# A change to a kernel

A Trainium2 kernel in raw Bass. Each change is traced through the code before it is run; then its result is given, and at the end why.

## The inputs

The reference program's inputs, by name, type and shape:

~~~text
x: float32 [128, 32, 256]
ctx_1024: float32 [128, 257, 256]
L0_xattn_Wq: float32 [256, 256]
L0_xattn_bq: float32 [256]
L0_xattn_Wk: float32 [256, 256]
L0_xattn_bk: float32 [256]
L0_xattn_Wv: float32 [256, 256]
L0_xattn_bv: float32 [256]
L0_attn_Wq: float32 [128, 256]
L0_attn_bq: float32 [128]
L0_attn_Wk: float32 [128, 256]
L0_attn_bk: float32 [128]
L0_attn_Wv: float32 [128, 256]
L0_attn_bv: float32 [128]
L0_attn_Wo: float32 [256, 128]
L0_attn_bo: float32 [256]
L0_ffn_w1: float32 [1024, 256]
L0_ffn_w2: float32 [256, 1024]
L1_xattn_wq: float32 [16, 16, 16]
L1_xattn_bq: float32 [16, 16]
L1_xattn_wk: float32 [16, 16, 16]
L1_xattn_bk: float32 [16, 16]
L1_xattn_wv: float32 [16, 16, 16]
L1_xattn_bv: float32 [16, 16]
L1_xattn_wo: float32 [256, 256]
L1_xattn_bo: float32 [256]
L1_attn_Wq: float32 [256, 256]
L1_attn_bq: float32 [256]
L1_attn_Wk: float32 [256, 256]
L1_attn_bk: float32 [256]
L1_attn_Wv: float32 [256, 256]
L1_attn_bv: float32 [256]
L1_ffn_router_w: float32 [8, 256]
L1_ffn_w1: float32 [8, 256, 1024]
L1_ffn_w2: float32 [8, 1024, 256]
~~~

## The kernel

This version passes the check below. Parts that the changes do not touch are left out, as marked.

~~~python
from contextlib import ExitStack
import numpy as np
import concourse.bass as bass
from concourse import mybir
F32 = mybir.dt.float32
BF16 = mybir.dt.bfloat16
U32 = mybir.dt.uint32
I32 = mybir.dt.int32
ALU = mybir.AluOpType
ACT = mybir.ActivationFunctionType
AX = mybir.AxisListType.X
P = 128
S = 32
NB = P // S
D = 256
H = D // P
# ... lines 17 to 19 left out
HEADS = 16
DH = D // HEADS
RG = 4
HG = 2
GD = HG * DH
OWN = RG * DH
HS = HG * S
FF = 1024
FK = FF // P
EXP = 8
TOPK = 2
# ... lines 31 to 37 stand in the diff
ROWS = ["x0_bv", "a0_bo", "x1_bo", "a1_bv"]
COLS = ["x1_bq", "x1_bv", "a1_bq"]
class Signal:
    def __init__(self, handle, per):
        self.handle, self.per = handle, per
    def at(self, r, k):
        return r * self.per + k
def most_blocks(tokens):
    return (tokens * TOPK + EXP * (P - 1)) // P
def build(nc, t_in, out):
    tiles = t_in["x"].shape[0]
# ... lines 49 to 56 left out
    with top:
# ... lines 58 to 65 left out
        const, at = {}, 0
# ... lines 67 to 69 left out
        ident = const["ident"]
# ... lines 71 to 100 left out
        self.handle, self.names = handle, names
    def at(self, tile, name):
        return tile * len(self.names) + self.names.index(name) + 1
# ... lines 104 to 114 left out
def W(eng, s, t, k):
    eng.wait_ge(s.handle, s.at(t, k))
class Routing:
    def __init__(self, sb, sem, tiles):
        self.tiles = tiles
# ... lines 120 to 150 left out
def count_on_tensor(nc, pe, r, const, g, b, total):
    mm = nc.tensor.matmul
# ... lines 153 to 162 left out
        i = nc.tensor.matmul(b[0:1, k * P:(k + 1) * P], r.tab[:, k:k + 1], const["ident"][:], start=True, stop=True)
    i.then_inc(r.tab_ps, 1)
class RoutingOnVector:
    def __init__(self, nc, dve, r, const, cap, counts, logits_ok=None):
        self.v_, self.dve, self.r, self.const, self.cap, self.counts, self.logits_ok = nc.vector, dve, r, const, cap, counts, logits_ok
    def clear(self):
        r, v_ = self.r, self.v_
# ... lines 170 to 178 left out
        r, v_, dve = self.r, self.v_, self.dve
# ... lines 180 to 183 left out
        r, v_, dve = self.r, self.v_, self.dve
# ... lines 185 to 187 left out
        r, v_, dve = self.r, self.v_, self.dve
# ... lines 189 to 191 left out
        r, v_, dve = self.r, self.v_, self.dve
# ... lines 193 to 195 left out
        r, v_, dve = self.r, self.v_, self.dve
# ... lines 197 to 199 left out
        r, v_, dve = self.r, self.v_, self.dve
# ... lines 201 to 203 left out
        r, v_, dve = self.r, self.v_, self.dve
# ... lines 205 to 207 left out
        r, v_, dve = self.r, self.v_, self.dve
# ... lines 209 to 211 left out
        r, v_, dve = self.r, self.v_, self.dve
# ... lines 213 to 215 left out
        r, v_, dve = self.r, self.v_, self.dve
# ... lines 217 to 219 left out
        r, v_, dve = self.r, self.v_, self.dve
# ... lines 221 to 223 left out
        r, v_, dve = self.r, self.v_, self.dve
# ... lines 225 to 230 left out
        r, v_, dve = self.r, self.v_, self.dve
# ... lines 232 to 234 left out
        r, v_, dve = self.r, self.v_, self.dve
# ... lines 236 to 238 left out
        r, v_, dve = self.r, self.v_, self.dve
# ... lines 240 to 242 left out
        r, v_, dve = self.r, self.v_, self.dve
# ... lines 244 to 247 left out
        r, v_, dve = self.r, self.v_, self.dve
# ... lines 249 to 252 left out
        r, v_, dve = self.r, self.v_, self.dve
# ... lines 254 to 256 left out
        r, v_, dve = self.r, self.v_, self.dve
# ... lines 258 to 260 left out
        r, v_, dve = self.r, self.v_, self.dve
# ... lines 262 to 264 left out
        r, v_, dve = self.r, self.v_, self.dve
# ... lines 266 to 268 left out
        r, v_, dve = self.r, self.v_, self.dve
# ... lines 270 to 272 left out
        r, v_, dve = self.r, self.v_, self.dve
# ... lines 274 to 276 left out
        r, v_, dve = self.r, self.v_, self.dve
# ... lines 278 to 280 left out
        r, v_, dve = self.r, self.v_, self.dve
# ... lines 282 to 284 left out
        r, v_, dve = self.r, self.v_, self.dve
# ... lines 286 to 288 left out
        r, v_, dve = self.r, self.v_, self.dve
# ... lines 290 to 292 left out
        r, v_, dve = self.r, self.v_, self.dve
# ... lines 294 to 304 left out
        r, v_, dve = self.r, self.v_, self.dve
# ... lines 306 to 309 left out
        r, v_, dve, const = self.r, self.v_, self.dve, self.const
# ... lines 311 to 379 left out
        r, v_, dve = self.r, self.v_, self.dve
# ... lines 381 to 383 left out
def stack_phase(nc, first, t_in, const, logits, ps, constants, consts_loaded, zero, contexts, w2, w2_in, table, table_in, tab_i, places, places_in, rt,
                xnorm, out, tiles, cap, sem, sig, sb, sb_loop):
    ident = const["ident"]
# ... lines 387 to 422 left out
    ATT = ("cross0", "self0", "self1")
    qT = {n: sb(f"{n}_qT", [P, H, P]) for n in ("cross0", "self0", "query1")}
# ... lines 425 to 427 left out
    masked = {n: small(n, "masked", P) for n in ATT[1:]}
# ... lines 429 to 432 left out
    probT = {n: sb(f"{n}_probT", [P, KT if n == "cross0" else 1, P]) for n in ATT}
# ... lines 434 to 440 left out
    xb3, x5, xn5 = [[both[:, q, :] for q in (0, 1)] for both in (xb3_both, x5_both, xn5_both)]
    x3, x4 = sb("x3", [P, D]), sb("x4", [P, D])
    xb = {n: small(n, "x_bias", D) for n in ATT}
    qblk = [sb(f"query_blocks{q}", [P, H, NB, HG, S]) for q in (0, 1)]
    outT_both = sb("x1_outT", [P, 2, H, P])
# ... lines 446 to 454 stand in the diff
    p1_both, p1T_both = sb_loop("x1_prob", [P, 2, RG, KEYS]), sb_loop("x1_probT", [P, 2, RG, KT, P])
# ... lines 456 to 486 left out
    act_s = {n: Steps(sem("scalar_" + n), v) for n, v in {
        "cross0": ["normT", "q", "probs", "probsT", "attT"],
        "self0": ["normT", "qkv", "probs", "probsT", "attT"],
        "ffn_in": ["inT"],
        "ffn": ["gelu0", "gelu1", "hiddenT"],
        "query1": ["normT", "q"],
        "self1": ["normT", "v", "probs", "probsT"],
        "router": ["normT"]}.items()}
    dve_s = {n: Steps(sem("vector_" + n), v) for n, v in {
        "cross0": ["max", "inv", "att", "x"],
        "self0": ["masked", "max", "inv", "scaled", "x"],
        "ffn_in": QUANT,
        "ffn": QUANT + ["x"],
        "self1_in": ["x"],
        "self1": ["q", "masked", "max", "inv", "x5"],
        "router": ["logits"]}.items()}
    mom_s = {n: Steps(sem("vector_moments_" + n), ["stats", "moments"]) for n in LN_OF}
    norm_s = {n: Steps(sem("vector_norm_" + n), ["norm"]) for n in LN_OF}
    rstd_s = {n: Steps(sem("pool_rstd_" + n), ["var", "rstd"]) for n in LN_OF}
    bias_s = {n: Steps(sem("pool_bias_" + n), ["x_bias"]) for n in ("cross0", "self0", "query1", "self1")}
    blocks_s = Steps(sem("pool_query_blocks"), ["blocks"])
    def unit_sig(name, per=1):
# ... lines 509 to 517 stand in the diff
    def group_at(s, turn):
# ... lines 519 to 528 left out
                    yield first + i
# ... lines 530 to 537 stand in the diff
    def W_if(eng, t, s, k):
        if 0 <= t < tiles:
            W(eng, s, t, k)
    def W_bank(eng, *before):
        for t, *readers in before:
            if 0 <= t < tiles:
                for s, k in readers:
                    W(eng, s, t, k)
                return
    def unit_before(t, u, d):
        return (t, u - d) if u >= d else (t - 1, u - d + NB)
    def halves(ap):
        return ap[:, 0:H * P].rearrange("p (h t) -> p h t", h=H)
    CLOSING = {"s1_v_scores": 2, "s1_probs_T": 2, "s1_values": 2, "s1_out": 1, "s1_norm_T": 1, "ro_norm_T": 3, "s1_q": 1, "s1_qT": 2, "s1_masked": 2, "s1_inv": 2, "ro_norm": 3, "s1_x5": 2,
               "s1_x": 1, "s1_moments": 1, "ro_moments": 2, "s1_norm": 1, "s1_v": 2, "s1_probs": 2, "s1_bias": 2, "ro_rstd": 3, "s1_rstd": 1, "ro_logits": 4,
# ... lines 553 to 559 stand in the diff
    def tensor_steps(pe):
        mm = nc.tensor.matmul
        tr = nc.tensor.transpose
        def product(out, pairs):
# ... lines 564 to 566 left out
        def product_in_halves(out, pairs):
# ... lines 568 to 584 stand in the diff
                W_bank(pe, (t + 4, (act_s["cross0"], "probs")), (t - 1, (dve_s["self1"], "x5")), (t - 2, (dve_s["self1"], "x5")))
# ... lines 586 to 589 left out
        def W_counts(t):
# ... lines 591 to 595 left out
        def s1_out(t):
            W(pe, f1_ok, t, NB)
            W_bank(pe, (t - 1, (act_s["self1"], "probsT")))
            product_in_halves(bank(B["s1_out"])[:, 0:D], [(outT[t % 2][:, k, :], x1_W[:, k, :]) for k in range(H)]).then_inc(pe_s["self1"].handle, 1)
        def s1_norm_T(t):
# ... lines 601 to 605 left out
        def s1_q(t):
# ... lines 607 to 610 left out
        def s1_v_scores(t):
            W(pe, dve_s["self1"], t, "q")
            W_counts(t)
            W_bank(pe, (t + 3, (act_s["ffn"], "gelu1")), (t + 2, (act_s["query1"], "q")), (t - 1, (dve_s["self1"], "x5")))
            product(bank(B["s1_v_scores"])[:, 0:D], [(xnT["self1"][:, k, :], full["a1_Wv"][:, k, :]) for k in range(H)])
# ... lines 616 to 626 stand in the diff
            W_bank(pe, (t + 3, (o1_ok, 2)), (t + 2, (o1_ok, 3)), (t - 1, (act_s["router"], "normT")))
# ... lines 628 to 630 left out
        def ro_logits(t):
# ... lines 632 to 638 stand in the diff
            v_.bn_stats(st6[part][:], src).then_inc(mom_s[part].handle, 1)
# ... lines 640 to 642 left out
        def normalise(part, t, src, dst):
            W(dve, rstd_s[part], t, "rstd")
            v_.tensor_scalar(dst, src, mv[part][:, 0:1], rstd[part][:], ALU.subtract, ALU.mult).then_inc(norm_s[part].handle, 1)
        def masked_max(part, t, src, scale, mask):
            v_.scalar_tensor_tensor(masked[part][:], src, scale, mask[:], ALU.mult, ALU.add).then_inc(dve_s[part].handle, 1)
            W(dve, dve_s[part], t, "masked")
            v_.tensor_reduce(nmax[part][:], masked[part][:], AX, ALU.max, negate=True).then_inc(dve_s[part].handle, 1)
        def inverse_sum(part, t):
            W(dve, act_s[part], t, "probs")
# ... lines 652 to 666 stand in the diff
            v_.tensor_tensor(x4[:], bank(B["s1_out"])[:, 0:D], xb3[t % 2][:], ALU.add).then_inc(dve_s["self1_in"].handle, 1)
        def s1_moments(t):
            W(dve, dve_s["self1_in"], t, "x")
            moments("self1", t, x4[:])
        def s1_norm(t):
            normalise("self1", t, x4[:], xn["self1"][:])
        def s1_qT(t):
            W(dve, pe_s["self1"], t, "q")
            v_.tensor_tensor(q1T[:], halves(bank(B["s1_q"])), a1_c[:].unsqueeze(2).broadcast_to([P, H, P]), ALU.add).then_inc(dve_s["self1"].handle, 1)
        def s1_masked(t):
            W(dve, act_s["self1"], t, "v")
            masked_max("self1", t, bank(B["s1_v_scores"])[:, D:D + P], float(D) ** -0.5, const["band"])
        def s1_inv(t):
            inverse_sum("self1", t)
        def s1_x5(t):
# ... lines 682 to 686 left out
            v_.scalar_tensor_tensor(x5[q][:], bank(B["s1_values"])[:, 0:D], rinv["self1"][:], xb["self1"][:], ALU.mult, ALU.add).then_inc(dve_s["self1"].handle, 1)
        def ro_moments(t):
            W(dve, dve_s["self1"], t, "x5")
            moments("router", t, x5[t % 2][:])
        def ro_norm(t):
            dve.wait_ge(n_saved[t % 2], (t - t % 2) * 8 + 16)
            normalise("router", t, x5[t % 2][:], xn5[t % 2][:])
# ... lines 694 to 700 stand in the diff
            W(act, pe_s["self1"], t, "normT")
            A(xnT["self1"][:], halves(bank(B["s1_norm_T"])), ACT.Copy).then_inc(act_s["self1"].handle, 1)
        def s1_v(t):
            W(act, pe_s["self1"], t, "v_scores")
            A(val["self1"][:], bank(B["s1_v_scores"])[:, 0:D], ACT.Copy).then_inc(act_s["self1"].handle, 1)
        def s1_probs(t):
            W(act, dve_s["self1"], t, "max")
            A(prob["self1"][:], masked["self1"][:], ACT.Exp, bias=nmax["self1"][:], accum_out=rsum["self1"][:]).then_inc(act_s["self1"].handle, 1)
        def s1_probs_T(t):
            W(act, pe_s["self1"], t, "probsT")
            A(probT["self1"][:, 0, :], bank(B["s1_probs_T"])[:, 0:P], ACT.Copy).then_inc(act_s["self1"].handle, 1)
        def ro_norm_T(t):
            W(act, pe_s["router"], t, "normT")
            A(xnT["router"][:], halves(bank(B["ro_norm_T"])), ACT.Copy).then_inc(act_s["router"].handle, 1)
        return s1_norm_T, s1_v, s1_probs, s1_probs_T, ro_norm_T
    def gpsimd_steps(pool):
        tt = nc.gpsimd.tensor_tensor
        def inverse_std(part, t):
            W(pool, mom_s[part], t, "moments")
            tt(ve[part][:], mv[part][:, 1:2], eps[:], ALU.add).then_inc(rstd_s[part].handle, 1)
            W(pool, rstd_s[part], t, "var")
            tt(rstd[part][:], ve[part][:], minus_half[:], ALU.pow).then_inc(rstd_s[part].handle, 1)
        def plus_bias(part, dst, src, name):
            tt(dst[:], src[:], rows[name][:], ALU.add).then_inc(bias_s[part].handle, 1)
        def s1_rstd(t):
            inverse_std("self1", t)
        def s1_bias(t):
            W(pool, dve_s["self1_in"], t, "x")
            W_if(pool, t - 1, dve_s["self1"], "x5")
# ... lines 730 to 736 stand in the diff
            sp.dma_start(out[t], x5[t % 2][:]).then_inc(x_saved[t % 2], 16)
        def save_norm(t):
# ... lines 739 to 745 stand in the diff
            for q in (0, 1):
# ... lines 747 to 749 left out
    with nc.Block() as block:
        @block.sync
        def _(sp):
# ... lines 753 to 759 left out
            def load_batch(t, m, b):
                sp.dma_start(cT[m][:, b], t_in["cT"][t, :, b]).then_inc(c_in[m], 16)
                sp.dma_start(cn[m][:, b], t_in["cn"][t, :, b]).then_inc(c_in[m], 16)
                if b == NB - 1:
                    sp.dma_start(lastk[m], t_in["lastk"][t].rearrange("p (b d) -> p b d", b=NB)).then_inc(c_in[m], 16)
            def load_context(t, m):
                sp.dma_start(cT[m], t_in["cT"][t]).then_inc(c_in[m], 16)
                sp.dma_start(cn[m], t_in["cn"][t]).then_inc(c_in[m], 16)
                sp.dma_start(lastk[m], t_in["lastk"][t].rearrange("p (b d) -> p b d", b=NB)).then_inc(c_in[m], 16)
            def next_x(t):
                if t + RING < tiles:
                    W(sp, dve_s["cross0"], t, "x")
# ... lines 772 to 778 stand in the diff
            save_x, save_norm, load_w2, saved = sync_steps(sp)
# ... lines 780 to 826 left out
        def _(pe):
            mm = nc.tensor.matmul
# ... lines 829 to 845 left out
            def setup_scales():
                pe.wait_ge(su_q, 3)
                mm(ps[:, 2, 2 * D - 2:2 * D], const["ones"][:], fw_abs[:], start=True, stop=True).then_inc(su_mm, 1)
            def setup_folds():
# ... lines 850 to 863 left out
                pe.wait_ge(su_cp, 1)
# ... lines 865 to 871 stand in the diff
                for h in range(H):
                    i = tr(bank(B["c0_norm_T"])[:, h * P:(h + 1) * P], xn["cross0"][:, h * P:(h + 1) * P], ident[:])
                i.then_inc(pe_s["cross0"].handle, 1)
            def c0_q(t):
# ... lines 876 to 881 left out
            def c0_scores(t):
                if t == 0:
                    keep_busy(1)
# ... lines 885 to 891 stand in the diff
                        i = mm(bank(B["c0_scores"])[b * S:(b + 1) * S, 0:KEYS], qT["cross0"][:, k, b * S:(b + 1) * S], cT[m][:, b, k, :], start=k == 0, stop=k == H - 1)
# ... lines 893 to 903 left out
            def c0_values(t):
# ... lines 905 to 911 left out
            def c0_att_T(t):
# ... lines 913 to 918 left out
            def c0_out(t):
# ... lines 920 to 925 left out
            def s0_norm_T(t):
# ... lines 927 to 949 left out
            def s0_out(t):
                W(pe, act_s["self0"], t, "attT")
                mm(bank(B["s0_out"])[:, 0:D], attT["self0"][:, 0, :], a0_woT[:], start=True, stop=True).then_inc(pe_s["self0"].handle, 1)
            def ff_in_T(t):
# ... lines 954 to 960 left out
            def ff_up0(t):
# ... lines 962 to 966 left out
            def ff_up1(t):
# ... lines 968 to 978 left out
            def q1_norm_T(t):
# ... lines 980 to 985 left out
            def q1_q(t):
# ... lines 987 to 992 left out
            def unit_scores(t, u):
                if u == 0:
                    W(pe, blocks_s, t, "blocks")
                last = unit_before(t, u, 1)
# ... lines 997 to 1008 left out
            def values_of(t, u, b):
# ... lines 1010 to 1016 left out
                i.then_inc(v1_ps.handle, 1)
            def unit_values(t, u):
# ... lines 1019 to 1029 stand in the diff
                at(s + 1, ff_hidden_T)
                at(s - 4, ro_logits)
# ... lines 1032 to 1037 left out
                at(s, unit_probs_T, 2, 0)
                route_counts(s - 1)
# ... lines 1040 to 1046 stand in the diff
                at(s + 3, c0_values)
                at(s, unit_values, 1)
# ... lines 1049 to 1054 left out
                at(s + 3, c0_out)
# ... lines 1056 to 1075 stand in the diff
                at(s, s1_out)
# ... lines 1077 to 1080 left out
        def _(act):
            A = nc.scalar.activation
            nc.scalar.dma_start(fw_raw[0].rearrange("p (h f) -> p h f", h=H), t_in["f1"].rearrange("(h p) f -> p h f", p=P)).then_inc(fw_in, 16)
            nc.scalar.dma_start(fw_raw[1].rearrange("p (k d) -> p k d", k=FK), t_in["f2"].rearrange("(k p) d -> p k d", p=P)).then_inc(fw_in, 16)
# ... lines 1085 to 1091 left out
            def c0_norm_T(t):
                W(act, pe_s["cross0"], t, "normT")
                A(xnT["cross0"][:], halves(bank(B["c0_norm_T"])), ACT.Copy).then_inc(act_s["cross0"].handle, 1)
            def c0_q(t):
# ... lines 1096 to 1105 left out
            def c0_att_T(t):
                W(act, pe_s["cross0"], t, "attT")
                A(attT["cross0"][:], halves(bank(B["c0_att_T"])), ACT.Copy).then_inc(act_s["cross0"].handle, 1)
            def s0_norm_T(t):
# ... lines 1110 to 1128 left out
            def ff_in_T(t):
# ... lines 1130 to 1141 left out
            def q1_norm_T(t):
                W(act, pe_s["query1"], t, "normT")
                A(xnT["query1"][:], halves(bank(B["q1_norm_T"])), ACT.Copy).then_inc(act_s["query1"].handle, 1)
            def q1_q(t):
# ... lines 1146 to 1151 left out
            def unit_probs(t, u, r):
                if r == 0:
                    last = unit_before(t, u, 2)
# ... lines 1155 to 1161 left out
            s1_norm_T, s1_v, s1_probs, s1_probs_T, ro_norm_T = scalar_steps(act)
# ... lines 1163 to 1219 left out
        def _(pool):
            tt = nc.gpsimd.tensor_tensor
            nc.gpsimd.memset(zero[:], 0.0).then_inc(zero_ok, 1)
            nc.gpsimd.memset(minus_half[:], -0.5)
            nc.gpsimd.memset(eps[:], EPS).then_inc(half_set, 1)
# ... lines 1225 to 1231 stand in the diff
                m = t % RING
# ... lines 1233 to 1252 left out
            def q1_blocks(t):
                W(pool, act_s["query1"], t, "q")
                for h in range(H):
                    i = tt(qblk[t % 2][:, h], qT["query1"][:, h, :].rearrange("p (b q) -> p b q", b=NB).unsqueeze(2).broadcast_to([P, NB, HG, S]),
                           const["head_of_dim"][:].unsqueeze(1).unsqueeze(3).broadcast_to([P, NB, HG, S]), ALU.mult)
# ... lines 1258 to 1271 stand in the diff
                if (t, k) == (0, 0):
                    pool.wait_ge(entries_in, 16)
                    pool.wait_ge(table_ok, 16)
                if t == GROUPS[g][0] and k == 0:
                    W(pool, routed, g, "place")
                    pool.wait_ge(waits_carried, g + 1)
                    tt(rt.waiting[:], const["row"][:], const["row"][:], ALU.add).then_inc(waits_carried, 1)
# ... lines 1279 to 1285 left out
            def first_gather(u):
                W(pool, first.from_ok, u, 1)
                pool.wait_ge(waits_carried, IN_FIRST + 1 + u)
                tt(rt.waiting[:], const["row"][:], const["row"][:], ALU.add).then_inc(waits_carried, 1)
                pool.wait_ge(waits_carried, IN_FIRST + 2 + u)
# ... lines 1291 to 1302 stand in the diff
                at(s, s1_bias)
# ... lines 1304 to 1314 stand in the diff
                at(s + 3, q1_rstd)
# ... lines 1316 to 1321 left out
        def _(dve):
# ... lines 1323 to 1327 left out
            v_.tensor_scalar(rows["x0_bv"][:], rows["x0_bv"][:], float(D) ** -0.5, None, ALU.mult).then_inc(su_first, 1)
            v_.tensor_scalar(full["x0_Wv"][:], full["x0_Wv"][:], float(D) ** -0.5, None, ALU.mult).then_inc(su_first, 1)
            def setup_sizes():
                dve.wait_ge(consts_loaded, 16)
                v_.tensor_copy(identb[:], ident[:]).then_inc(su_q, 1)
# ... lines 1333 to 1335 left out
            def setup_scales():
# ... lines 1337 to 1341 left out
                for n in (0, 1):
                    v_.tensor_scalar(fw_raw[n], fw_raw[n], fw_inv[:, n:n + 1], MAGIC, ALU.mult, ALU.add).then_inc(su_q, 1)
# ... lines 1344 to 1364 left out
                v_.tensor_tensor(rows["x1_bo"][:], ps[:, 1, 0:D], rows["x1_bo"][:], ALU.add).then_inc(su_cp, 1)
# ... lines 1366 to 1372 stand in the diff
                moments("cross0", t, xin[m][:])
# ... lines 1374 to 1379 left out
                v_.tensor_reduce(nmax["cross0"][:], bank(B["c0_scores"])[:, 0:KEYS], AX, ALU.max, negate=True).then_inc(dve_s["cross0"].handle, 1)
# ... lines 1381 to 1384 left out
            def c0_att(t):
                W(dve, pe_s["cross0"], t, "values")
                v_.scalar_tensor_tensor(att[:], lastq[t % RING][:], prob["cross0"][:, KEYS - 1:KEYS], bank(B["c0_values"])[:, 0:D], ALU.mult, ALU.add).then_inc(dve_s["cross0"].handle, 1)
                if t == 0:
                    setup_rounded()
            def c0_x(t):
# ... lines 1391 to 1393 left out
                v_.scalar_tensor_tensor(x1[t % 2][:], bank(B["c0_out"])[:, 0:D], rinv["cross0"][:], xb["cross0"][:], ALU.mult, ALU.add).then_inc(dve_s["cross0"].handle, 1)
# ... lines 1395 to 1415 left out
                v_.tensor_tensor(x2[t % 2][:], bank(B["s0_out"])[:, 0:D], xb["self0"][:], ALU.add).then_inc(dve_s["self0"].handle, 1)
# ... lines 1417 to 1419 left out
            def row_scale(part, t, n, src):
# ... lines 1421 to 1423 left out
                v_.tensor_scalar(am[:, c], am[:, c], EPS, 1.0 / 127.0, ALU.max, ALU.mult).then_inc(d.handle, 1)
                W(dve, d, t, "clip")
                v_.reciprocal(qs[:, c], am[:, c]).then_inc(d.handle, 1)
                v_.tensor_scalar(dq[:, c], am[:, c], fw_scale[:, c], None, ALU.mult).then_inc(d.handle, 1)
            def quantise(part, t, n, src, rounded, q):
                d = dve_s[part]
                W(dve, d, t, "qscale")
                v_.tensor_scalar(rounded[:], src[:], qs[:, n:n + 1], MAGIC, ALU.mult, ALU.add).then_inc(d.handle, 1)
# ... lines 1432 to 1444 left out
            def ff_quantise_hidden(t):
                quantise("ffn", t, 1, hid, hid, hq)
            def ff_x(t):
                W(dve, pe_s["ffn"], t, "down")
                W(dve, dve_s["ffn"], t, "dequant")
                v_.scalar_tensor_tensor(x3[:], bank(B["ff_down"])[:, 0:D], dq[:, 1:2], x2[t % 2][:], ALU.mult, ALU.add).then_inc(dve_s["ffn"].handle, 1)
            def q1_moments(t):
                W(dve, dve_s["ffn"], t, "x")
                moments("query1", t, x3[:])
            def q1_norm(t):
                normalise("query1", t, x3[:], xn["query1"][:])
            def unit_max(t, u, j):
                if j == 0:
# ... lines 1458 to 1464 stand in the diff
            first_table = rv.block_table(0, 0, IN_FIRST * GROUP)
# ... lines 1466 to 1487 left out
            def slot(s):
                at(s, unit_own, 0)
                at(s + 1, ff_x)
                at(s + 1, q1_moments)
# ... lines 1492 to 1498 stand in the diff
                at(s + 2, ff_moments)
# ... lines 1500 to 1508 left out
                at(s + 3, c0_x)
# ... lines 1510 to 1516 stand in the diff
                at(s + 1, unit_max, 0, 1)
# ... lines 1518 to 1531 stand in the diff
                routing(s - 1, 6)
# ... lines 1533 to 1551 left out
def expert_phase(nc, first, closing, t_in, const, ps, xnorm, table, table_in, places, places_in, tab_i, rt, w2, w2_in, out, tiles, blocks, cap, sem, sig, sb):
    ident = const["ident"]
# ... lines 1554 to 1576 left out
    sync_steps, tensor_steps, scalar_steps, gpsimd_steps, vector_steps = closing
# ... lines 1578 to 1596 left out
    with nc.Block() as block:
        @block.vector
        def _(dve):
# ... lines 1600 to 1606 stand in the diff
                if is_at(u, 0, first_n):
# ... lines 1608 to 1613 left out
            def down_copy(u, b, n=None):
# ... lines 1615 to 1619 left out
                v_.tensor_scalar(ye[b][:], ps[:, 3, 0:D], gate_of[b][:], None, ALU.mult).then_inc(ye_ok.handle, 1)
# ... lines 1621 to 1657 left out
            s1_qT(tiles - 2)
# ... lines 1659 to 1667 stand in the diff
            s1_x5(tiles - 2)
# ... lines 1669 to 1696 left out
            down_copy(blocks - 1, (blocks - 1) % 2)
# ... lines 1698 to 1704 stand in the diff
                    t = nc.tensor.transpose(ps[:, 2, h * P:(h + 1) * P], xe[b][:, h * P:(h + 1) * P], ident[:])
# ... lines 1706 to 1738 left out
            def block_products(u, b, n=None):
# ... lines 1740 to 1748 left out
                if is_at(u, 12):
# ... lines 1750 to 1757 stand in the diff
            s1_values(tiles - 2)
# ... lines 1759 to 1787 left out
        def _(act):
            A = nc.scalar.activation
            s1_norm_T, s1_v, s1_probs, s1_probs_T, ro_norm_T = scalar_steps(act)
# ... lines 1791 to 1816 left out
            skewed(act, block_gelu)
# ... lines 1818 to 1824 stand in the diff
            carriers = [0]
# ... lines 1826 to 1861 left out
            def add_block(u):
                W(pool, ye_ok, u, 1)
                if u > 0:
# ... lines 1865 to 1870 stand in the diff
            s1_rstd(tiles - 1)
# ... lines 1872 to 1926 left out
def shape_constants(np, tiles, blocks):
# ... lines 1928 to 1930 left out
    c = {}
# ... lines 1932 to 1940 stand in the diff
    c["row"] = p[:, None].astype(f)
# ... lines 1942 to 1951 left out
def lay_out(np, v):
    a = {n: np.asarray(x) for n, x in v.items()}
    B = a["x"].shape[0]
    tiles = B // NB
# ... lines 1956 to 1978 left out
    for n in ("wq", "wk", "wv"):
        w = np.zeros((P, H, P), np.float32)
        for h in range(HEADS):
# ... lines 1982 to 1988 stand in the diff
    d["m_w2"] = a["L1_ffn_w2"].reshape(EXP, FK, P, D).transpose(0, 2, 1, 3)
# ... lines 1990 to 2003 left out
~~~

## The check

Each version is built for the chip and then run in the instruction-level simulator with its race detector on. The run must end, and the outputs must be finite and agree with the reference within bounds. A version can fail by a data race, a semaphore race, a deadlock, NaN or inf, wrong values, a read of memory that it has not written, or a refusal by the build. The simulator fills memory that was never written with NaN and refuses most reads of bytes that still belong to an earlier tile.

## Change 1, to the kernel above

~~~diff
--- before.py
+++ after.py
@@ -31,7 +31,7 @@
 EPS = 1e-5
 MAGIC = 1.5 * 2.0 ** 23
 MASKED = -1e30
-WIDTH = {"ident": P, "causal": P, "band": P, "half_of_row": H, "head_of_dim": HG, "fold": HS, "before": P,
+WIDTH = {"ident": P, "causal": P, "band": P, "head_of_dim": HG, "before": P,
          "ones": P, "rev8": EXP, "row": 1, "eids": EXP, "column_of": EXP}
 FULL = ["x0_Wv", "a1_Wv"]
 SETUP = ["x0_Wq_T", "x0_Wk_T", "x1_woT", "a1_Wq_T", "a1_Wk_T"]
@@ -446,9 +446,8 @@
     outT = [outT_both[:, q] for q in (0, 1)]
     nmax1, rsum1, rinv1 = [[sb(f"{n}{q}", [P, RG]) for q in (0, 1)] for n in ("x1_nmax", "x1_rsum", "x1_rinv")]
     lastv = [sb(f"x1_lastv{q}", [P, OWN]) for q in (0, 1)]
-    select = [sb(f"x1_select{q}", [P, H, RG]) for q in (0, 1)]
     own = [sb(f"x1_own{q}", [P, OWN]) for q in (0, 1)]
-    om = [sb(f"x1_own_half{q}", [P, H, RG, DH]) for q in (0, 1)]
+    scaled = [sb(f"x1_scaled{q}", [P, OWN]) for q in (0, 1)]
     fw = [sb_loop("f1", [P, H, FF], BF16), sb_loop("f2", [P, FK, D], BF16)]
     hid = sb_loop("ffn_hidden", [P, FF])
     hq, hqT = sb_loop("ffn_hq", [P, FF], BF16), sb_loop("ffn_hqT", [P, FK, P], BF16)
@@ -509,9 +508,9 @@
         return sig(name, per * NB)
     s1_ps, m1_ok, e1_ok = unit_sig("x1_scores_in_psum"), unit_sig("x1_row_max", 2), unit_sig("x1_probs", RG)
     t1_ps, t1_ok = unit_sig("x1_probsT_in_psum", 2), unit_sig("x1_probsT_ready", 2)
-    r1_ok, lv_ok, sel_ok = unit_sig("x1_row_sum_inverted"), unit_sig("x1_last_key_values"), unit_sig("x1_selection")
-    v1_ps, o1_ok, om_ok = unit_sig("x1_values_in_psum"), unit_sig("x1_last_key_added"), unit_sig("x1_own_columns")
-    f1_ps, f1_ok = unit_sig("x1_folded_in_psum"), unit_sig("x1_folded_ready")
+    r1_ok, lv_ok = unit_sig("x1_row_sum_inverted"), unit_sig("x1_last_key_values")
+    v1_ps, o1_ok = unit_sig("x1_values_in_psum"), unit_sig("x1_last_key_added")
+    n1_ok, f1_ok = unit_sig("x1_values_scaled"), unit_sig("x1_values_turned")
     entries_in, table_ok, waits_carried = sem("entries_loaded"), sem("table_filled"), sem("table_waits_carried")
     GROUPS, routed = rt.GROUPS, rt.routed
     place, entries = rt.place, rt.entries
@@ -530,8 +529,8 @@
     def bank(n):
         return ps[:, n, :]
     B = {"ff_hidden_T": 6, "ro_logits": 4, "s0_scores": 5, "c0_scores": 7, "V0": 5, "ff_down": 6, "s0_probs_T": 4, "rw": 7, "c0_probs_T": 5, "s0_values":
-         4, "f0": 6, "s0_out": 4, "q1_norm_T": 7, "c0_values": 5, "V1": 6, "q1_q": 7, "s1_norm_T": 4, "c0_att_T": 5, "ro_norm_T": 6, "c0_out": 5, "ff_in_T": 7,
-         "s1_q": 4, "ff_up0": 6, "f1": 5, "ff_up1": 7, "V2": 6, "V3": 5, "s1_v_scores": 7, "c0_norm_T": 6, "f2": 4, "s0_norm_T": 5, "c0_q": 6, "f3": 7,
+         4, "s0_out": 4, "q1_norm_T": 7, "c0_values": 5, "V1": 6, "q1_q": 7, "s1_norm_T": 4, "c0_att_T": 5, "ro_norm_T": 6, "c0_out": 5, "ff_in_T": 7,
+         "s1_q": 4, "ff_up0": 6, "ff_up1": 7, "V2": 6, "V3": 5, "s1_v_scores": 7, "c0_norm_T": 6, "s0_norm_T": 5, "c0_q": 6,
          "s1_probs_T": 4, "s0_qkv": 5, "s1_values": 7, "s1_out": 4}
     def W(eng, s, r, k):
         eng.wait_ge(s.handle, s.at(r, k))
@@ -553,7 +552,7 @@
                "save_norm": 3, "save_x": 2}
     def at(t, step, *unit):
         name = step.__name__
-        left = CLOSING.get(name, int(name in ("unit_own", "unit_fold", "unit_folded") and unit[0] >= 2))
+        left = CLOSING.get(name, int(name in ("unit_own", "unit_scaled", "unit_turned") and unit[0] >= 2))
         if 0 <= t < tiles - left:
             step(t, *unit)
     SLOTS = range(-AHEAD, tiles + BEHIND)
@@ -568,17 +567,6 @@
             for h in range(H):
                 t = product(out[:, h * P:(h + 1) * P], [(a, b[:, h * P:(h + 1) * P]) for a, b in pairs])
             return t
-        def unit_fold(t, u):
-            W(pe, om_ok, t, u + 1)
-            if u == 0:
-                W_bank(pe, (t + 1, (dve_s["ffn"], "x")), (t - 1, (o1_ok, 3)))
-            if u == 1:
-                W_bank(pe, (t + 3, (dve_s["cross0"], "x")), (t, (o1_ok, 1)))
-            if u == 2:
-                W_bank(pe, (t - 1, (dve_s["self1"], "q")), (t + 2, (dve_s["self0"], "x")))
-            if u == 3:
-                W_bank(pe, (t - 1, (dve_s["self1"], "masked")), (t + 2, (act_s["ffn"], "gelu1")))
-            mm(bank(B[f"f{u}"])[:, 0:HS], om[u % 2][:].rearrange("p h r d -> p (h r d)"), const["fold"][:], start=True, stop=True).then_inc(f1_ps.handle, 1)
         def route_counts(t):
             g = group_at(t, 2)
             if g is not None:
@@ -616,11 +604,9 @@
             product(bank(B["s1_v_scores"])[:, D:D + P], [(q1T[:, k, :], xnT["self1"][:, k, :]) for k in range(H)]).then_inc(pe_s["self1"].handle, 1)
         def s1_probs_T(t):
             W(pe, act_s["self1"], t, "probs")
-            W_bank(pe, (t + 1, (f1_ok, 3)))
             tr(bank(B["s1_probs_T"])[:, 0:P], prob["self1"][:], ident[:]).then_inc(pe_s["self1"].handle, 1)
         def s1_values(t):
             W(pe, act_s["self1"], t, "probsT")
-            W_bank(pe, (t + 1, (f1_ok, 4)))
             mm(bank(B["s1_values"])[:, 0:D], probT["self1"][:, 0, :], val["self1"][:], start=True, stop=True).then_inc(pe_s["self1"].handle, 1)
         def ro_norm_T(t):
             W(pe, norm_s["router"], t, "norm")
@@ -632,7 +618,7 @@
             W(pe, act_s["router"], t, "normT")
             W_bank(pe, (t + 3, (dve_s["self1_in"], "x")), (t + 2, (act_s["self1"], "probsT")), (t - 1, (dve_s["router"], "logits")))
             product(bank(B["ro_logits"])[:, 0:EXP], [(xnT["router"][:, k, :], router[:, k, :]) for k in range(H)]).then_inc(pe_s["router"].handle, 1)
-        return product, product_in_halves, unit_fold, route_counts, W_counts, s1_out, s1_norm_T, s1_q, s1_v_scores, s1_probs_T, s1_values, ro_norm_T, ro_logits
+        return product, product_in_halves, route_counts, W_counts, s1_out, s1_norm_T, s1_q, s1_v_scores, s1_probs_T, s1_values, ro_norm_T, ro_logits
     def vector_steps(dve):
         v_ = nc.vector
         def moments(part, t, src):
@@ -652,15 +638,14 @@
             v_.reciprocal(rinv[part][:], rsum[part][:]).then_inc(dve_s[part].handle, 1)
         def unit_own(t, u):
             q = u % 2
+            before = unit_before(t, u, 2)
             W(dve, v1_ps, t, u + 1)
-            W(dve, sel_ok, t, u + 1)
+            W(dve, lv_ok, t, u + 1)
+            W_if(dve, before[0], n1_ok, before[1] + 1)
             v_.tensor_tensor(own[q][:], bank(B[f"V{u}"])[:, 0:OWN], lastv[q][:], ALU.add).then_inc(o1_ok.handle, 1)
-            W(dve, o1_ok, t, u + 1)
-            v_.tensor_tensor(om[q][:], own[q][:].rearrange("p (r d) -> p r d", r=RG).unsqueeze(1).broadcast_to([P, H, RG, DH]),
-                             select[q][:].unsqueeze(3).broadcast_to([P, H, RG, DH]), ALU.mult).then_inc(om_ok.handle, 1)
-        def unit_folded(t, u):
-            W(dve, f1_ps, t, u + 1)
-            v_.tensor_copy(outT[t % 2][:, :, u * S:(u + 1) * S], bank(B[f"f{u}"])[:, 0:HS].rearrange("p (e q) -> p e q", e=HG)).then_inc(f1_ok.handle, 1)
+        def unit_turned(t, u):
+            W(dve, n1_ok, t, u + 1)
+            v_.transpose(outT[t % 2][:, :, u * S:(u + 1) * S], scaled[u % 2][:].rearrange("p (j c) -> p j c", j=H)).then_inc(f1_ok.handle, 1)
         def s1_x(t):
             W(dve, pe_s["self1"], t, "out")
             W(dve, bias_s["query1"], t, "x_bias")
@@ -694,7 +679,7 @@
         def ro_logits(t):
             W(dve, pe_s["router"], t, "logits")
             v_.tensor_copy(logits[:, t, :], bank(B["ro_logits"])[:, 0:EXP]).then_inc(dve_s["router"].handle, 1)
-        return moments, normalise, masked_max, inverse_sum, unit_own, unit_folded, s1_x, s1_moments, s1_norm, s1_qT, s1_masked, s1_inv, s1_x5, ro_moments, ro_norm, ro_logits
+        return moments, normalise, masked_max, inverse_sum, unit_own, unit_turned, s1_x, s1_moments, s1_norm, s1_qT, s1_masked, s1_inv, s1_x5, ro_moments, ro_norm, ro_logits
     def scalar_steps(act):
         A = nc.scalar.activation
         def s1_norm_T(t):
@@ -730,7 +715,15 @@
             plus_bias("self1", xb["self1"], x4, "a1_bv")
         def ro_rstd(t):
             inverse_std("router", t)
-        return inverse_std, plus_bias, s1_rstd, s1_bias, ro_rstd
+        def unit_scaled(t, u):
+            q = u % 2
+            before = unit_before(t, u, 2)
+            W_if(pool, before[0], f1_ok, before[1] + 1)
+            W(pool, r1_ok, t, u + 1)
+            W(pool, o1_ok, t, u + 1)
+            tt(scaled[q][:].rearrange("p (r d) -> p r d", r=RG), own[q][:].rearrange("p (r d) -> p r d", r=RG),
+               rinv1[q][:].unsqueeze(2).broadcast_to([P, RG, DH]), ALU.mult).then_inc(n1_ok.handle, 1)
+        return inverse_std, plus_bias, s1_rstd, s1_bias, ro_rstd, unit_scaled
     def sync_steps(sp):
         def save_x(t):
             W(sp, dve_s["self1"], t, "x5")
@@ -739,7 +732,7 @@
             W(sp, norm_s["router"], t, "norm")
             sp.dma_start(xnorm[t], xn5[t % 2][:]).then_inc(n_saved[t % 2], 16)
         def load_w2(t):
-            W(sp, om_ok, t, NB)
+            W(sp, o1_ok, t, NB)
             for e in (2 * (t % RING), 2 * (t % RING) + 1):
                 sp.dma_start(w2[:, e], t_in["m_w2"][e]).then_inc(w2_in, 16)
         def saved():
@@ -772,7 +765,7 @@
                     load_x(t + RING, t % RING)
             def next_batch(t, b):
                 if t + RING < tiles:
-                    W(sp, om_ok, t, b + 1)
+                    W(sp, o1_ok, t, b + 1)
                     load_batch(t + RING, t % RING, b)
                 elif b == NB - 1 and t < tiles - 1:
                     load_w2(t)
@@ -865,7 +858,7 @@
                 for k in range(H):
                     t = mm(ps[:, 1, 0:D], bv_rep[:, k, :], setup_w["x1_woT"][:, k, :], start=k == 0, stop=k == H - 1)
                 t.then_inc(su_mm, 1)
-            product, product_in_halves, unit_fold, route_counts, W_counts, s1_out, s1_norm_T, s1_q, s1_v_scores, s1_probs_T, s1_values, ro_norm_T, ro_logits = tensor_steps(pe)
+            product, product_in_halves, route_counts, W_counts, s1_out, s1_norm_T, s1_q, s1_v_scores, s1_probs_T, s1_values, ro_norm_T, ro_logits = tensor_steps(pe)
             def c0_norm_T(t):
                 W(pe, norm_s["cross0"], t, "norm")
                 W_bank(pe, (t - 4, (o1_ok, 3)), (t - 2, (act_s["ffn"], "gelu0")), (t - 1, (act_s["cross0"], "q")))
@@ -885,7 +878,7 @@
                 m = t % RING
                 W(pe, act_s["cross0"], t, "q")
                 W_counts(t - 5)
-                W_bank(pe, (t - 5, (dve_s["self1"], "x5")), (t - 4, (f1_ok, 4)), (t - 2, (act_s["ffn"], "gelu1")), (t - 1, (act_s["cross0"], "probs")))
+                W_bank(pe, (t - 5, (dve_s["self1"], "x5")), (t - 2, (act_s["ffn"], "gelu1")), (t - 1, (act_s["cross0"], "probs")))
                 pe.wait_ge(c_in[m], (t - m) // RING * C_IN + C_FIRST)
                 for k in range(H):
                     for b in range(NB):
@@ -1019,11 +1012,11 @@
                 if u == 0:
                     W_bank(pe, (t + 2, (dve_s["self0"], "masked")), (t - 1, (o1_ok, 4)))
                 if u == 1:
-                    W_bank(pe, (t, (f1_ok, 1)))
+                    W_bank(pe, (t + 1, (dve_s["ffn"], "x")), (t - 1, (o1_ok, 3)))
                 if u == 2:
                     W_bank(pe, (t + 2, (act_s["ffn"], "gelu0")), (t - 3, (act_s["router"], "normT")))
                 if u == 3:
-                    W_bank(pe, (t, (f1_ok, 2)))
+                    W_bank(pe, (t + 3, (dve_s["cross0"], "x")), (t, (o1_ok, 1)))
                 values_of(t, u, bank(B[f"V{u}"]))
             def slot(s):
                 at(s, unit_probs_T, 1, 1)
@@ -1040,7 +1033,6 @@
                 at(s + 3, c0_probs_T)
                 at(s + 2, s0_values)
                 at(s, unit_probs_T, 2, 1)
-                at(s, unit_fold, 0)
                 at(s + 2, s0_out)
                 at(s, unit_scores, 3)
                 at(s + 1, q1_norm_T)
@@ -1056,20 +1048,17 @@
                 at(s + 2, ff_in_T)
                 at(s - 1, s1_q)
                 at(s + 2, ff_up0)
-                at(s, unit_fold, 1)
                 at(s + 2, ff_up1)
                 at(s + 1, unit_scores, 0)
                 at(s, unit_values, 2)
                 at(s, unit_values, 3)
                 at(s - 1, s1_v_scores)
                 at(s + 4, c0_norm_T)
-                at(s, unit_fold, 2)
                 at(s + 1, unit_probs_T, 0, 0)
                 at(s + 3, s0_norm_T)
                 at(s + 1, unit_probs_T, 0, 1)
                 at(s + 4, c0_q)
                 at(s + 1, unit_scores, 1)
-                at(s, unit_fold, 3)
                 at(s - 1, s1_probs_T)
                 at(s + 3, s0_qkv)
                 at(s - 1, s1_values)
@@ -1225,7 +1214,7 @@
             pool.wait_ge(half_set, 1)
             pool.wait_ge(consts_loaded, 16)
             pool.wait_ge(su_first, FIRST)
-            inverse_std, plus_bias, s1_rstd, s1_bias, ro_rstd = gpsimd_steps(pool)
+            inverse_std, plus_bias, s1_rstd, s1_bias, ro_rstd, unit_scaled = gpsimd_steps(pool)
             def c0_rstd(t):
                 inverse_std("cross0", t)
             def c0_bias(t):
@@ -1258,14 +1247,10 @@
                 i.then_inc(blocks_s.handle, 1)
             def unit_last(t, u):
                 last = unit_before(t, u, 2)
-                W_if(pool, last[0], om_ok, last[1] + 1)
+                W_if(pool, last[0], o1_ok, last[1] + 1)
                 W(pool, e1_ok, t, RG * u + RG)
                 tt(lastv[u % 2][:].rearrange("p (r d) -> p r d", r=RG), lastk[t % RING][:, u, :].rearrange("p (r d) -> p r d", r=RG),
                    p1[u % 2][:, :, KEYS - 1:KEYS].broadcast_to([P, RG, DH]), ALU.mult).then_inc(lv_ok.handle, 1)
-            def unit_select(t, u):
-                W(pool, r1_ok, t, u + 1)
-                tt(select[u % 2][:], const["half_of_row"][:].unsqueeze(2).broadcast_to([P, H, RG]),
-                   rinv1[u % 2][:].unsqueeze(1).broadcast_to([P, H, RG]), ALU.mult).then_inc(sel_ok.handle, 1)
             pool.sem_inc(waits_carried, 1)
             def write_entry(t, k):
                 g = [n for n, (first, _) in enumerate(GROUPS) if first <= t][-1]
@@ -1291,12 +1276,13 @@
                 nc.gpsimd.indirect_dma_start(first.xe[u][:], None, xnorm[0:IN_FIRST * GROUP].rearrange("t p d -> (t p) d"),
                                              bass.IndirectOffsetOnAxis(ap=first.from_ix[u][:], axis=0)).then_inc(first.xe_in[u], 16)
             def slot(s):
-                at(s + 1, unit_select, 2)
+                at(s + 1, unit_scaled, 1)
                 at(s + 2, q1_blocks)
                 at(s + 1, unit_last, 3)
                 at(s + 4, s0_rstd)
                 at(s + 4, s0_bias)
-                at(s + 1, unit_select, 3)
+                at(s + 1, unit_scaled, 2)
+                at(s + 1, unit_scaled, 3)
                 scatter_behind(s, s + 1, 3)
                 at(s + 2, unit_last, 0)
                 at(s + 2, q1_bias)
@@ -1304,11 +1290,10 @@
                 at(s - 1, ro_rstd)
                 if s == tiles - 3:
                     first_gather(0)
-                at(s + 2, unit_select, 0)
                 at(s + 5, c0_bias)
                 at(s + 2, unit_last, 1)
                 at(s + 1, s1_rstd)
-                at(s + 2, unit_select, 1)
+                at(s + 2, unit_scaled, 0)
                 scatter_behind(s, s + 2, 0)
                 if s == tiles - 3:
                     first_gather(1)
@@ -1366,7 +1351,7 @@
             for q in (0, 1):
                 dve.sem_inc(x_saved[q], 16)
                 dve.sem_inc(n_saved[q], 16)
-            moments, normalise, masked_max, inverse_sum, unit_own, unit_folded, s1_x, s1_moments, s1_norm, s1_qT, s1_masked, s1_inv, s1_x5, ro_moments, ro_norm, ro_logits = vector_steps(dve)
+            moments, normalise, masked_max, inverse_sum, unit_own, unit_turned, s1_x, s1_moments, s1_norm, s1_qT, s1_masked, s1_inv, s1_x5, ro_moments, ro_norm, ro_logits = vector_steps(dve)
             def c0_moments(t):
                 m = t % RING
                 dve.wait_ge(x_in[m], (t - m) * (32 // RING) + 32)
@@ -1458,7 +1443,9 @@
                     W(dve, s1_ps, t, u + 1)
                 v_.tensor_reduce(nmax1[u % 2][:, 2 * j:2 * j + 2], ps[:, 2 * j:2 * j + 2, 0:KEYS], AX, ALU.max, negate=True).then_inc(m1_ok.handle, 1)
             def unit_inverse(t, u):
+                before = unit_before(t, u, 2)
                 W(dve, e1_ok, t, RG * u + RG)
+                W_if(dve, before[0], n1_ok, before[1] + 1)
                 v_.reciprocal(rinv1[u % 2][:], rsum1[u % 2][:]).then_inc(r1_ok.handle, 1)
             RoutingOnVector(nc, dve, rt, const, cap, None).clear()
             rv = RoutingOnVector(nc, dve, rt, const, cap, lambda g: bank(B["rw"]), dve_s["router"])
@@ -1492,7 +1479,7 @@
                 routing(s - 1, 2)
                 at(s + 3, c0_inv)
                 at(s - 1, s1_norm)
-                at(s, unit_folded, 0)
+                at(s, unit_turned, 0)
                 at(s + 1, q1_norm)
                 at(s + 2, s0_x)
                 at(s, unit_max, 3, 0)
@@ -1510,7 +1497,7 @@
                 routing(s - 1, 4)
                 at(s + 3, s0_moments)
                 at(s + 5, c0_moments)
-                at(s, unit_folded, 1)
+                at(s, unit_turned, 1)
                 at(s - 1, s1_qT)
                 at(s + 3, s0_norm)
                 at(s + 1, unit_max, 0, 0)
@@ -1518,14 +1505,14 @@
                 at(s, unit_own, 2)
                 at(s, unit_own, 3)
                 at(s + 2, ff_hidden_scale)
-                at(s, unit_folded, 2)
+                at(s, unit_turned, 2)
                 at(s - 1, s1_masked)
                 if s == tiles - 2:
                     first_from(0)
                     first_from(1)
                 at(s + 2, ff_quantise_hidden)
                 at(s + 1, unit_max, 1, 0)
-                at(s, unit_folded, 3)
+                at(s, unit_turned, 3)
                 routing(s - 1, 5)
                 at(s + 1, unit_max, 1, 1)
                 at(s - 1, s1_inv)
@@ -1600,7 +1587,7 @@
             v_ = nc.vector
             rv = RoutingOnVector(nc, dve, rt, const, cap, lambda g: late_counts)
             second_table = rv.block_table(1, first_n, tiles)
-            moments, normalise, masked_max, inverse_sum, unit_own, unit_folded, s1_x, s1_moments, s1_norm, s1_qT, s1_masked, s1_inv, s1_x5, ro_moments, ro_norm, ro_logits = vector_steps(dve)
+            moments, normalise, masked_max, inverse_sum, unit_own, unit_turned, s1_x, s1_moments, s1_norm, s1_qT, s1_masked, s1_inv, s1_x5, ro_moments, ro_norm, ro_logits = vector_steps(dve)
             def column(u, n):
                 return dve.value_load(tab_i[round_of(u, n)][0:1, bass.ds(u + P, 1)], min_val=0, max_val=EXP * tiles)
             def stage_from(u, b, n=None):
@@ -1659,9 +1646,9 @@
             rows_copy(0, 0)
             unit_own(tiles - 1, 2)
             unit_own(tiles - 1, 3)
-            unit_folded(tiles - 1, 2)
+            unit_turned(tiles - 1, 2)
             s1_masked(tiles - 2)
-            unit_folded(tiles - 1, 3)
+            unit_turned(tiles - 1, 3)
             stage_from(2, 0)
             s1_inv(tiles - 2)
             ro_norm(tiles - 3)
@@ -1698,7 +1685,7 @@
         @block.tensor
         def _(pe):
             mm = nc.tensor.matmul
-            product, product_in_halves, unit_fold, route_counts, W_counts, s1_out, s1_norm_T, s1_q, s1_v_scores, s1_probs_T, s1_values, ro_norm_T, ro_logits = tensor_steps(pe)
+            product, product_in_halves, route_counts, W_counts, s1_out, s1_norm_T, s1_q, s1_v_scores, s1_probs_T, s1_values, ro_norm_T, ro_logits = tensor_steps(pe)
             def rows_T(u, b):
                 pe.wait_ge(xe_in[b], (u - b) * 8 + 16)
                 for h in range(H):
@@ -1750,8 +1737,6 @@
                     table_rows_on_tensor(nc, pe, rt, const, 1, late_counts)
             rows_T(0, 0)
             s1_v_scores(tiles - 2)
-            unit_fold(tiles - 1, 2)
-            unit_fold(tiles - 1, 3)
             up(0, 0, 4)
             s1_probs_T(tiles - 2)
             up(0, 4, 5)
@@ -1818,7 +1803,7 @@
         @block.gpsimd
         def _(pool):
             g = nc.gpsimd
-            inverse_std, plus_bias, s1_rstd, s1_bias, ro_rstd = gpsimd_steps(pool)
+            inverse_std, plus_bias, s1_rstd, s1_bias, ro_rstd, unit_scaled = gpsimd_steps(pool)
             pool.sem_inc(carried, 1)
             sources = [x.rearrange("t p d -> (t p) d") for x in (xnorm[0:IN_FIRST * GROUP], xnorm)]
             sums = [x.rearrange("t p d -> (t p) d") for x in (out[0:IN_FIRST * GROUP], out)]
@@ -1865,6 +1850,8 @@
                     pool.wait_ge(ye_out[(u - 1) % 2], (u + 1) // 2 * 16)
                 carrier()
                 add_rows(u, u % 2)
+            unit_scaled(tiles - 1, 2)
+            unit_scaled(tiles - 1, 3)
             s1_bias(tiles - 2)
             ro_rstd(tiles - 3)
             gather_block(2)
@@ -1932,9 +1919,7 @@
     c["ident"] = np.eye(P, dtype=f)
     c["causal"] = np.where(same & (p[None, :] <= p[:, None]), 0.0, MASKED).astype(f)
     c["band"] = np.where(same & (abs(p[None, :] - p[:, None]) <= 2), 0.0, MASKED).astype(f)
-    c["half_of_row"] = (p[:, None] // HS == np.arange(H)[None, :]).astype(f)
     c["head_of_dim"] = ((p % GD // DH)[:, None] == np.arange(HG)[None, :]).astype(f) * f(DH ** -0.5)
-    c["fold"] = (p[:, None] % HS == np.arange(HS)[None, :]).astype(f)
     c["before"] = (p[:, None] < p[None, :]).astype(f)
     c["ones"] = np.ones((P, P), f)
     c["rev8"] = np.broadcast_to((EXP - np.arange(EXP)).astype(f), (P, EXP))
@@ -1982,7 +1967,7 @@
             lo = h * DH % P
             w[lo:lo + DH, h * DH // P, lo:lo + DH] = a["L1_xattn_" + n][h]
         d["x1_" + n] = w
-    d["x1_wv"] = d["x1_wv"].reshape(P, H, RG, HG, DH).transpose(0, 1, 3, 2, 4).reshape(P, H, P)
+    d["x1_wv"] = d["x1_wv"].reshape(P, H, H, RG // H, HG, DH).transpose(0, 1, 2, 4, 3, 5).reshape(P, H, P)
     d["router"] = a["L1_ffn_router_w"].T
     d["f1"], d["f2"] = a["L0_ffn_w1"].T, a["L0_ffn_w2"].T
     d["m_w1"] = a["L1_ffn_w1"].reshape(EXP, H, P, FF).transpose(0, 2, 1, 3)
~~~

### Trace

1. Inventory, in diff order.
 - `WIDTH`: drops `half_of_row` and `fold`.
 - SBUF: `select` and `om` go, `scaled` [P,64] x2 arrives through `sb`.
 - Signals: `sel_ok`, `om_ok`, `f1_ps` go; `n1_ok` arrives; `f1_ok` now counts transposes.
 - `B`: f0 (6), f1 (5), f2 (4), f3 (7) go.
 - `at`: the names become `unit_scaled` and `unit_turned`.
 - `unit_fold` is removed, with its four bank waits. `s1_probs_T` and `s1_values` each lose an `f1_ok` wait.
 - `unit_own` waits `lv_ok` and older `n1_ok`. `unit_turned` is a Vector transpose. `unit_scaled` is a GpSimd multiply.
 - `load_w2`, `next_batch` and `unit_last` wait `o1_ok` instead of `om_ok`.
 - `c0_scores` loses its `f1_ok` term. `unit_values` 1 and 3 get new bank waits.
 - GpSimd slot: `unit_scaled` replaces `unit_select`, at other places. `unit_inverse` waits older `n1_ok`.
 - Closing phase: folds removed, scaled/turned 2 and 3 added.
 - Host: two constants dropped, `x1_wv` columns reordered.

2. Values. Query blocks are (e, q) per half h, so row p = 64h+32e+q, and column 16r+d belongs to head 8h+2r+e. Old: the fold gave outT partition 64h+16r+d, chunk e. New: 32x32 blocks give outT[64h+32e+c, j, q] = scaled[64h+32e+q, 32j+c]. With r = 2j+r', c = 16r'+d, so the partition is 64h+32e+16r'+d and the chunk is j.

3. Does the weight follow? The old host order inside chunk h was (e, r, d): each 64-column half fed chunk e at partition 64h. The new reshape is (h, j, r', e, d), head in chunk 4j+2r'+e = 2r+e, transposed to (h, j, e, r', d). Column 64j+32e+16r'+d matches step 2 if the setup copies halves as the old layout needs. The setup lines are left out, but they served (h, e, r, d) and are unchanged; the same half mapping gives the right rows. `bv_rep` against `x1_woT` does not use this permutation.

4. Scaling. `scaled = own * rinv1` per r; formerly `select` held rinv times the half mask. Same product, same rounding of one factor. No term is lost.

5. Operands. The transpose reads fp32 [128,2,32] and writes [128,2,32] with chunk step 128 elements. Each innermost run is exactly one 32-wide block, both in SBUF, 64 elements each side. The Trainium skill gives VectorE 32x32 blocks into SBUF, both dims divisible by 32; it does not say how a 3-D pattern is treated. The GpSimd multiply touches SBUF only, and a stride-0 input was already in use there.

6. Buffer reuse, unit (t,u) with q = u%2.
 - `own`: rewritten after `W_if(dve, before[0], n1_ok, before[1] + 1)`. For (5,0), before is (4,2), value 4*4+3=19, the third scale of tile 4.
 - `scaled`: waits `f1_ok` of the unit two back, so the transpose has read it. At t=0, u=0,1, before[0] is -1 and no wait is due.
 - `rinv1`: `unit_inverse` waits `n1_ok` two units back.
 - `lastv`: rewritten after `o1_ok`, the only reader's increment.

7. `outT[t%2]` is rewritten by `unit_turned(t,0)`. The fold's PE order used to cover `s1_out(t-2)`. Now Vector has passed `s1_x(t-2)`, which waits `W(dve, pe_s["self1"], t, "out")`, slots earlier. Covered.

8. Context reload on `o1_ok`: cn is read before `v1_ps`, cT earlier still, and lastk by `unit_last`, whose `lv_ok` is waited on by `unit_own`. All reads precede the increment.

9. Bank 6: f0 sat after ff_down(t+1) and before V1. V1 now has `(t + 1, (dve_s["ffn"], "x")), (t - 1, (o1_ok, 3))`, exactly f0's waits. At t = tiles-1 no ffn, c0 or ff_up0 of a later tile exists, so V2(t-1) is the last user. Bank 5: V3 takes f1's waits, `cross0 x` of t+3 or V0's reader. The first covers c0_out; with t+3 out of range there is no such c0_out, and V0 is the last user.

10. Bank 4: does `s1_probs_T(s-1)` still follow the reader of `s1_q(s-1)`? `s1_v_scores` earlier on PE waits `dve_s["self1"], t, "q"`. And `s1_out(0)`, where `t - 1` is out of range: the last user is s0_out(2), read by `s0_x(2)`. It waits `f1_ok, 0, 4`; `unit_turned(0,3)` follows s0_x(2) in the Vector slot, and that queue is strict FIFO. Held.

11. Bank 7: `s1_values` waits ACT `probsT`, after ACT's copy `s1_v` and, through `max`, after Vector's masked read. `c0_scores` at t=4 (slot 1): t-5 is -1, falls to `(t - 2, gelu1)`, ff_up1(2), the true last user once f3 is gone.

12. Cycle between Vector and GpSimd? GpSimd for tile T: scaled 1, blocks(T+1), last 3, s0_rstd(T+3), s0_bias, scaled 2, scaled 3, last(T+1,0), ..., scaled(T+1,0). Vector: own 0, turned 0, ..., s0_moments(T+3), turned 1, s0_norm(T+3), own 2, own 3, turned 2, turned 3. Scaled 2 needs own 2, which needs lv 2 and s0_rstd, both earlier on GpSimd; own 3 needs last 3, also earlier. PE needs blocks(T+1) for its scores before V2: also earlier. `unit_scaled(T+1,0)` sits after `s1_rstd(T)`, whose moments on Vector precede turned(T+1,0). No loop.

13. Could `unit_inverse(T,3)` precede own(T,1) on Vector, making its new wait unmeetable? Its call is left out. But the former code had no wait on `sel_ok` in `unit_inverse`, and `unit_own` waited `sel_ok`, so own(T,1) likely already stands earlier, before the reuse of `rinv1`. The calls for (T+1,0) and (T+1,1) are not in the printed stretch up to turned(T,3), so `n1_ok` of (T,2) and (T,3) should already be met. This part leans on hidden order.

14. Closing. `at` leaves scaled/turned/own 2 and 3 of tiles-1 out of the loop; GpSimd runs scaled 2, 3, and Vector runs own 2, own 3, turned 2, masked, turned 3. Buffers come from `sb`, not `sb_loop`, so they persist. The removed folds carried PE's `om_ok` waits; `ro_norm_T(tiles-3)` has its own `(t + 2, (o1_ok, 3))` for bank 6. Any reuse of bank 5 there would be in lines left out.

15. Semaphore counts: `n1_ok` rises once per unit, `f1_ok` once, 4 per tile; `s1_out` waits `f1_ok, t, NB`. Each has one incrementing engine, and the GpSimd and Vector queues issue units in order 0,1,2,3. SBUF use falls: om and select give back more than `scaled` takes.

16. Weighing. No printed line yields a fault. The riskiest new access is the strided 3-D transpose into `outT`, closed by `W(dve, n1_ok, t, u + 1)` and by the block algebra matching the new `x1_wv` order; residual risk lies in that operand form and in the hidden calls of `unit_inverse`. The forecast is a pass.

Verdict before the run: it passes the check (chance of passing: 80 in 100).

### Result

The version failed with a data race.

~~~text
RaceCondition: Single-core race (core 0)
WRITE(x3) without proper synchronization with prior op READ(x3) which is Pool instruction #38, but this WRITE is only synchronized with Pool instructions through #37.
Prior Instruction I-15099 :  PL TensorTensor wait:S[vector_ffn]>=7 out=[dt.float32@x3_bias_set:[[512, 128], [1, 256]]] in=[dt.float32@x3_set:[[256, 128], [1, 256]], dt.float32@r_x1_bo_set:[[256, 128], [1, 256]]] op=AluOpType.add  update:S[pool_bias_query1]++1
Current Instruction I-17537 : DVE TensorScalarPtr wait:S[vector_ffn]>=11 out=[dt.float32@x3_set:[[256, 128], [1, 256]]] in=[dt.float32@ps_set+3072:[[4096, 128], [1, 256]], dt.float32@ffn_dequant_set+1:[[2, 128], [1, 1]], dt.float32@x2_1_set:[[256, 128], [1, 256]]] op0=AluOpType.mult reverse0=False op1=AluOpType.add reverse1=False apply_transpose=False is_tensor_scalar_addr=False is_scalar_tensor_tensor=True is_tensor_tensor_scan=False negate_second_output=False  update:S[vector_ffn]++1
~~~

## Trying a fix

The prior read is Pool #38, `q1_bias`, which reads `x3` after `vector_ffn` 7, the `x` of tile 0. The write is `ff_x(1)`, which waits for 11, the `dequant` of tile 1. GpSimd runs `unit_last(0,0)`, then `q1_bias(0)`. Vector runs `unit_own(0,0)`, then `ff_x(1)`. Formerly `unit_own` waited `sel_ok`, and `unit_select(t,0)` stood after `q1_bias(t)`. The change put `lv_ok` there, whose increment comes from `unit_last`, likely #37, one instruction too early. `unit_turned(0,0)` waits a later GpSimd step, but follows `ff_x`. With `x3` a single buffer, a repair must order the write of tile t behind the bias read of tile t-1. A wait in `ff_x` names that reader; delaying `unit_own` would only hide the dependence again. No other printed write shows this slip.

~~~diff
--- before.py
+++ after.py
@@ -1433,4 +1433,5 @@
                 W(dve, pe_s["ffn"], t, "down")
                 W(dve, dve_s["ffn"], t, "dequant")
+                W_if(dve, t - 1, bias_s["query1"], "x_bias")
                 v_.scalar_tensor_tensor(x3[:], bank(B["ff_down"])[:, 0:D], dq[:, 1:2], x2[t % 2][:], ALU.mult, ALU.add).then_inc(dve_s["ffn"].handle, 1)
             def q1_moments(t):
~~~

`bias_s["query1"]` rises once per tile, on the very instruction that reads `x3`, so the wait of `ff_x(t)` for tile t-1 covers the read. `q1_bias(t-1)` needs the `x` of tile t-1, already issued on Vector, and follows a step that `unit_own(t-1,0)` awaited, so no loop arises. No count or space changes. What remains is another dependence that `sel_ok` carried through hidden calls, or a hidden place of `unit_inverse`. Chance of passing: 77 in 100.

The patched version passed the check.

The pass confirms that ordering `ff_x` behind the bias read removes the reported race, and that the left-out place of `unit_inverse` brings no deadlock in this check; the patched version was not run on a chip. The body of `q1_bias` is left out of the listing: that it reads `x3` and raises `bias_s["query1"]` on that instruction is taken from the message. The patch cures the fault. It gives up only the overlap of that read with the next write of `x3`, which a single buffer cannot allow. Placing `at(s + 2, q1_bias)` before `at(s + 2, unit_last, 0)` would likely serve too; that was not run.

## Why change 1 failed

The deciding rule is that a semaphore wait orders an access on another engine before what follows the wait only if the awaited increment is made by that access or is ordered after it. Before the change these lines were protected by position alone: `sel_ok` for unit 0 was raised behind the bias read in the GpSimd slot.

The rule is the message's; the Trainium skill's architecture page agrees that engines run in parallel and that unsynchronised access to the same memory is a real hazard. A chip could overwrite `x3` during the read and corrupt the bias sum (not run).

The trace in hindsight. No step visited `x3`. Step 1 recorded that `unit_own` now waits `lv_ok`, but no step listed all that the removed wait had also ordered; step 13 named only the reuse of `rinv1`. Step 6 checked only `own`, `scaled`, `rinv1` and `lastv`, the buffers of the rewritten unit.

Step 12 came closest. It wrote the GpSimd order as "last(T+1,0), ..., scaled(T+1,0)" and looked only for a cycle. The dots hide `at(s + 2, q1_bias)`. `x3` is allocated once, in `x3, x4 = sb("x3", [P, D]), sb("x4", [P, D])`, and the printed `ff_x` has no wait on `bias_s["query1"]`, although `s1_x` has one for its own use of the bias.

Step 16's "No printed line yields a fault" was therefore false, and so was its placing of the residual risk in the transpose operand and in `unit_inverse`. The weight permutation in steps 2 and 3, and the value 19 in step 6, recount correctly.

To carry over. When a cross-engine wait is replaced by one on an earlier instruction of the same producer queue, list every instruction between the two and find what now orders its reads and writes before the waiting engine's next conflicting accesses, above all for single-buffered tiles.
